# A change to a kernel

A Trainium2 kernel in raw Bass. Each change is traced through the code before it is run; then its result is given, and at the end why.

## The inputs

The reference program's inputs, by name, type and shape:

~~~text
x: float32 [8, 256, 1024]
itok_B_0_2: int32 [8]
itok_B_0_23: int32 [8]
L0_cond_W: float32 [1024, 1024]
L0_cond_lora_A: float32 [5, 1024, 32]
L0_cond_lora_B_w: float32 [1024, 32]
L1_cond_W: float32 [1024, 1024]
L1_cond_b: float32 [1024]
L1_cond_lora_As: float32 [32, 1024, 16]
L1_cond_lora_Bs: float32 [32, 16, 1024]
~~~

## The kernel

This version passes the check below.

~~~python
from contextlib import ExitStack
import concourse.bass as bass
from concourse import mybir
ACT = mybir.ActivationFunctionType
ALU = mybir.AluOpType
F32 = mybir.dt.float32
F32R = mybir.dt.float32r
NC = 4
T = 512
NK = 8
NO = 8
R = 32
NB = 7
NR = 4
NZ = 2
WARM = 9
SCALE = (16.0 / 32.0, 32.0 / 16.0)
def pe_program():
    prog, pos = [], 0.0
    tile_end, la_end, start = {}, {}, {}
    def put(entry, cost):
        nonlocal pos
        prog.append(entry)
        pos += cost
    for ph in range(2 * NC):
        start[ph] = pos
        first = 4 if ph == 0 else 0
        mains = [(o, k) for k in range(NK) for o in range(first)]
        mains += [(o, k) for o in range(first, NO) for k in range(NK)]
        at_a = NK * max(first, 1) - 1
        waiting, ready = [], None
        for i, (o, k) in enumerate(mains):
            for j in range(3):
                put(("mm", ph, o, k, j), 1)
            if i == at_a:
                for n in range(NK):
                    for j in range(2):
                        put(("la", ph, n, j), 1)
                la_end[ph] = pos
                ready = i + 4
            if k == NK - 1:
                waiting.append(o)
            if ready is not None and i >= ready:
                for x in waiting:
                    put(("lb", ph, x), 1)
                    tile_end[ph * NO + x] = pos
                waiting = []
        assert not waiting
    return prog, tile_end, la_end, start
def bass_two_lora_layers(nc, x, labels, w0, a0, b0, w1, bias, a1, b1, out):
    prog, tile_end, la_end, start = pe_program()
    w_d = (w0, w1)
    items = []
    for k in range(NK):
        items += [("x", 0, k), ("w", 0, k, 0)]
    items.insert(5, ("a", 0))
    items += [("b", 0, 0), ("b", 0, 1)]
    items += [("w", 0, k, 1) for k in range(NK)]
    items += [("w", 1, k, h) for h in range(2) for k in range(NK)]
    items = [((0.78 * n - 1.8) / 0.216, it) for n, it in enumerate(items)]
    early = len(items)
    assert items[-1][0] < start[1]
    for c in range(NC):
        s0, s1 = start[2 * c], start[2 * c + 1]
        items.append((s1 - 60, ("a", 2 * c + 1)))
        items += [(s1 + 12 + 4 * h, ("b", 2 * c + 1, h)) for h in range(2)]
        if c + 1 < NC:
            items += [(s1 + 20 + 6 * k, ("x", c + 1, k)) for k in range(NK)]
            items.append((s1 + 90, ("a", 2 * c + 2)))
    items.sort(key=lambda e: e[0])
    number = {it: n for n, (_, it) in enumerate(items)}
    slot_of = [n % (NR + NZ) if n < early else n % NR for n in range(len(items))]
    last_in = [max([m for m in range(n) if slot_of[m] == slot_of[n]], default=None) for n in range(len(items))]
    ctx = ExitStack()
    with ctx:
        def sb(name, shape, dt):
            return ctx.enter_context(nc.sbuf_tensor(name, shape, dt))
        def sem(name):
            return ctx.enter_context(nc.semaphore(name))
        wh = [sb(f"wh{l}", [128, NK, 1024], F32R) for l in range(2)]
        wl = [sb(f"wl{l}", [128, NK, 1024], F32R) for l in range(2)]
        vh = [sb(f"vh{l}", [128, NK, T], F32R) for l in range(2)]
        vl = [sb(f"vl{l}", [128, NK, T], F32R) for l in range(2)]
        astk = sb("astk", [128, 2, NK, 4, R], F32R)
        bstk = [sb(f"bstk{l}", [128, 1024], F32R) for l in range(2)]
        pstk = sb("pstk", [128, T], F32R)
        slots = [sb(f"raw{i}", [128, 512], F32) for i in range(NR + NZ)]
        raw = [slots[i] for i in slot_of]
        zt = slots[NR:]
        bias_t = sb("bias_t", [128, NO], F32)
        label_t = sb("label_t", [1, 16], mybir.dt.int32)
        ps = [ctx.enter_context(nc.psum_tensor(f"ps{i}", [128, 512], F32)) for i in range(8)]
        pl = ps[7]
        s_raw = [sem(f"s_raw{i}") for i in range(NR + NZ)]
        s_con = sem("s_con")
        s_lab = sem("s_lab")
        s_hi = sem("s_hi")
        s_lo = sem("s_lo")
        s_mm = sem("s_mm")
        s_la = sem("s_la")
        s_ph = sem("s_ph")
        s_w0 = sem("s_w0")
        s_w1 = sem("s_w1")
        s_az = sem("s_az")
        s_pl = sem("s_pl")
        s_t = sem("s_t")
        s_y = sem("s_y")
        s_yh = sem("s_yh")
        s_ev = sem("s_ev")
        s_zo = [sem(f"s_zo{i}") for i in range(NZ)]
        def dmas(it):
            return {"x": 1, "w": 1, "a": 2}.get(it[0]) or (1 if it[1] % 2 == 0 else 8)
        landed, total = [], [0] * (NR + NZ)
        for n, (_, it) in enumerate(items):
            total[slot_of[n]] += 16 * dmas(it)
            landed.append(total[slot_of[n]])
        def wait_raw(eng, n):
            eng.wait_ge(s_raw[slot_of[n]], landed[n])
        def raw_a(n, l):
            r = R if l == 0 else R // 2
            return raw[n][:, 0:2 * NK * r].rearrange("p (b k r) -> p b k r", b=2, k=NK)
        def tile_of(ph, o):
            return ph * NO + o
        sp, act, dve = [], [], []
        label = {}
        def read_labels(ph):
            def emit(eng):
                if ph == 0:
                    eng.wait_ge(s_lab, 16)
                c, l = divmod(ph, 2)
                top = (4, 31)[l]
                for b in range(2):
                    i = 8 * l + 2 * c + b
                    label[ph, b] = eng.value_load(label_t[:, i:i + 1], min_val=0, max_val=top)
            return emit
        def load(n, it):
            def emit(eng):
                if last_in[n] is not None:
                    eng.wait_ge(s_lo, last_in[n] + 1)
                slot, done = raw[n], s_raw[slot_of[n]]
                if it[0] == "x":
                    eng.dma_start(slot[:, :], x[it[1], it[2]]).then_inc(done, 16)
                elif it[0] == "w":
                    eng.dma_start(slot[:, :], w_d[it[1]][it[2], it[3]]).then_inc(done, 16)
                elif it[0] == "a":
                    l = it[1] % 2
                    dst = raw_a(n, l)
                    for b in range(2):
                        src = (a0, a1)[l][bass.ds(label[it[1], b], 1)].rearrange("s p f -> (s p) f")
                        eng.dma_start(dst[:, b].rearrange("p k r -> p (k r)"), src).then_inc(done, 16)
                elif it[1] % 2 == 0:
                    eng.dma_start(slot[:, :], b0[it[2]].unsqueeze(0).to_broadcast([4, R, 512])).then_inc(done, 16)
                else:
                    for b in range(2):
                        src = b1[bass.ds(label[it[1], b], 1), it[2]].rearrange("s r f -> (s r) f")
                        for q in range(4):
                            p = q * R + b * R // 2
                            eng.dma_start(slot[p:p + R // 2, :], src).then_inc(done, 16)
            return emit
        def parts(n, it):
            if it[0] == "x":
                return raw[n][:, :], vh[0][:, it[2], :], vl[0][:, it[2], :], 1.0
            if it[0] == "w":
                o = slice(512 * it[3], 512 * (it[3] + 1))
                return raw[n][:, :], wh[it[1]][:, it[2], o], wl[it[1]][:, it[2], o], 1.0
            l = it[1] % 2
            o = slice(512 * it[2], 512 * (it[2] + 1))
            return raw[n][:, :], bstk[l][:, o], bstk[l][:, o], SCALE[l]
        def a_groups(n, l):
            if l == 0:
                return [(raw_a(n, l).rearrange("p b k r -> p (b k) r"),
                         astk[:, :, :, :, :].rearrange("p b k q r -> p (b k) q r"))]
            r = R // 2
            return [(raw_a(n, l)[:, b], astk[:, b, :, :, b * r:(b + 1) * r]) for b in range(2)]
        def high(n, it):
            def emit(eng):
                wait_raw(eng, n)
                if it[0] == "x" and it[1] > 0:
                    eng.wait_ge(s_ev, tile_of(2 * it[1] - 1, 0))
                if it[0] == "b" and it[1] > 1:
                    eng.wait_ge(s_mm, tile_of(it[1] - 1, 0))
                if it[0] != "a":
                    src, hi, _, scale = parts(n, it)
                    eng.activation(hi, src, ACT.Copy, scale=scale).then_inc(s_hi, 1)
                    return
                if it[1] > 0:
                    eng.wait_ge(s_la, it[1])
                else:
                    eng.wait_ge(s_w1, 1)
                if it[1] % 2:
                    eng.wait_ge(s_az, it[1] // 2 + 1)
                for src, dst in a_groups(n, it[1] % 2):
                    m, r = src.shape[1], src.shape[2]
                    ins = eng.activation(dst[:, :, 0:3, :], src.unsqueeze(2).to_broadcast([128, m, 3, r]), ACT.Copy)
                ins.then_inc(s_hi, 1)
            return emit
        def lows(n, it):
            def emit(eng):
                eng.wait_ge(s_hi, n + 1)
                if it[0] == "a":
                    for src, dst in a_groups(n, it[1] % 2):
                        ins = eng.tensor_tensor(dst[:, :, 3, :], src, dst[:, :, 0, :].bitcast(F32), ALU.subtract)
                    ins.then_inc(s_lo, 1)
                    return
                src, hi, lo, scale = parts(n, it)
                if it[0] != "b":
                    eng.tensor_tensor(lo, src, hi.bitcast(F32), ALU.subtract).then_inc(s_lo, 1)
                    return
                rows = slice(2 * R, 3 * R)
                eng.scalar_tensor_tensor(out=lo[rows], in0=src[rows], scalar=scale, in1=hi[rows].bitcast(F32),
                                         op0=ALU.mult, op1=ALU.subtract).then_inc(s_lo, 1)
            return emit
        for n, (p, it) in enumerate(items):
            if it[0] == "a":
                sp.append((p - 80.1, read_labels(it[1])))
            sp.append((p - 80, load(n, it)))
            act.append((p, high(n, it)))
            dve.append((p + 1.5, lows(n, it)))
        def high_p(ph):
            def emit(eng):
                eng.wait_ge(s_la, ph + 1)
                eng.activation(pstk[:, :], pl[:, :], ACT.Copy).then_inc(s_ph, 1)
            return emit
        def low_p(ph):
            def emit(eng):
                eng.wait_ge(s_ph, ph + 1)
                eng.tensor_tensor(pstk[R:2 * R, :], pl[R:2 * R, :], pstk[R:2 * R, :].bitcast(F32),
                                  ALU.subtract).then_inc(s_pl, 1)
            return emit
        for ph in range(2 * NC):
            act.append((la_end[ph] + 0.5, high_p(ph)))
            dve.append((la_end[ph] + 3.5, low_p(ph)))
        def first_add(g):
            ph, o = divmod(g, NO)
            l = ph % 2
            def emit(eng):
                eng.wait_ge(s_mm, g + 1)
                bank = ps[g % NB]
                if l == 0:
                    eng.tensor_tensor(bank[:, :], bank[:, :], vl[0][:, o, :].bitcast(F32),
                                      ALU.add).then_inc(s_t, 1)
                else:
                    if g == NO:
                        eng.wait_ge(s_con, 16)
                    eng.scalar_tensor_tensor(out=bank[:, :], in0=bank[:, :], scalar=bias_t[:, o:o + 1],
                                             in1=vl[1][:, o, :].bitcast(F32), op0=ALU.add,
                                             op1=ALU.add).then_inc(s_t, 1)
            return emit
        def blocks0(g):
            return (g // (2 * NO)) * NO + g % NO
        def second_add(g):
            ph, o = divmod(g, NO)
            n = blocks0(g)
            def emit(eng):
                eng.wait_ge(s_t, g + 1)
                bank = ps[g % NB]
                if ph % 2 == 0:
                    eng.tensor_tensor(bank[:, :], bank[:, :], vh[0][:, o, :].bitcast(F32),
                                      ALU.add).then_inc(s_y, 1)
                else:
                    if n >= NZ:
                        eng.wait_ge(s_zo[n % NZ], 16 * (n // NZ))
                    eng.tensor_tensor(zt[n % NZ][:, :], bank[:, :], vh[1][:, o, :].bitcast(F32),
                                      ALU.add).then_inc(s_ev, 1)
            return emit
        def high_y(g):
            o = g % NO
            def emit(eng):
                eng.wait_ge(s_y, blocks0(g) + 1)
                eng.activation(vh[1][:, o, :], ps[g % NB][:, :], ACT.Copy).then_inc(s_yh, 1)
            return emit
        def low_y(g):
            o = g % NO
            def emit(eng):
                eng.wait_ge(s_yh, blocks0(g) + 1)
                eng.tensor_tensor(vl[1][:, o, :], ps[g % NB][:, :], vh[1][:, o, :].bitcast(F32),
                                  ALU.subtract).then_inc(s_ev, 1)
            return emit
        def store(g):
            n = blocks0(g)
            def emit(eng):
                eng.wait_ge(s_ev, g + 1)
                eng.dma_start(out[g // (2 * NO), g % NO], zt[n % NZ][:, :]).then_inc(s_zo[n % NZ], 16)
            return emit
        free_at = 0.0
        for g in range(2 * NC * NO):
            e = max(tile_end[g], free_at)
            free_at = e + 8
            dve.append((e + 0.5, first_add(g)))
            dve.append((e + 3.5, second_add(g)))
            if (g // NO) % 2 == 0:
                act.append((e + 6.0, high_y(g)))
                dve.append((e + 8.4, low_y(g)))
            else:
                sp.append((e + 7.0, store(g)))
        for queue in (sp, act, dve):
            queue.sort(key=lambda e: e[0])
        with nc.Block() as block:
            @block.sync
            def _(eng):
                for n, (_, emit) in enumerate(sp):
                    if n == 2:
                        eng.dma_start(label_t[:, :], labels).then_inc(s_lab, 16)
                    if n == 12:
                        eng.dma_start(bias_t[:, :], bias).then_inc(s_con, 16)
                    emit(eng)
                for i in range(NZ):
                    eng.wait_ge(s_zo[i], 16 * (NC * NO // NZ))
            @block.scalar
            def _(eng):
                for _, emit in act:
                    emit(eng)
            @block.vector
            def _(eng):
                eng.memset(astk[:, 0, 0:4].rearrange("p k q r -> p (k q r)").bitcast(F32), 0.0).then_inc(s_w0, 1)
                for _, emit in dve:
                    emit(eng)
            @block.gpsimd
            def _(eng):
                for c in range(NC):
                    eng.wait_ge(s_la, 2 * c + 1)
                    for b in range(2):
                        r = R // 2
                        ins = eng.memset(astk[:, b, :, :, (1 - b) * r:(2 - b) * r].bitcast(F32), 0.0)
                    ins.then_inc(s_az, 1)
            @block.tensor
            def _(eng):
                eng.wait_ge(s_w0, 1)
                for i in range(WARM):
                    ins = eng.matmul(pl[:, :], astk[:, 0, 0].rearrange("p q r -> p (q r)"),
                                     astk[:, 0, 0:4].rearrange("p k q r -> p (k q r)"), start=True, stop=True)
                ins.then_inc(s_w1, 1)
                for entry in prog:
                    kind, ph = entry[0], entry[1]
                    c, l = divmod(ph, 2)
                    if kind == "mm":
                        _, _, o, k, j = entry
                        g = tile_of(ph, o)
                        wn = number["w", l, k, o // 4]
                        if j == 0:
                            if k == 0 and g >= NB:
                                eng.wait_ge(s_ev, g - NB + 1)
                            if c == 0:
                                eng.wait_ge(s_hi, wn + 1)
                            if l == 0:
                                eng.wait_ge(s_hi, number["x", c, k] + 1)
                            else:
                                eng.wait_ge(s_ev, tile_of(ph - 1, k) + 1)
                        elif j == 1 and l == 0:
                            eng.wait_ge(s_lo, number["x", c, k] + 1)
                        elif j == 2 and c == 0:
                            eng.wait_ge(s_lo, wn + 1)
                        w = (wl if j == 2 else wh)[l][:, k, 128 * o:128 * (o + 1)]
                        v = (vl if j == 1 else vh)[l][:, k, :]
                        eng.matmul(ps[g % NB][:, :], w, v, start=(k == 0 and j == 0), stop=False)
                    elif kind == "la":
                        _, _, k, j = entry
                        if k == 0 and j == 0:
                            eng.wait_ge(s_lo, number["a", ph] + 1)
                            if ph:
                                eng.wait_ge(s_pl, ph)
                        for b in range(2):
                            cols = slice(b * T // 2, (b + 1) * T // 2)
                            ins = eng.matmul(pl[:, cols], astk[:, b, k].rearrange("p q r -> p (q r)"),
                                             (vl if j else vh)[l][:, k, cols], start=(k == 0 and j == 0 and b == 0),
                                             stop=(k == NK - 1 and j == 1), skip_group_check=True)
                        if k == NK - 1 and j == 1:
                            ins.then_inc(s_la, 1)
                    else:
                        o = entry[2]
                        eng.wait_ge(s_pl, ph + 1)
                        if l == 1 or c == 0:
                            eng.wait_ge(s_lo, number["b", ph, o // 4] + 1)
                        eng.matmul(ps[tile_of(ph, o) % NB][:, :], bstk[l][:, 128 * o:128 * (o + 1)], pstk[:, :],
                                   start=False, stop=True).then_inc(s_mm, 1)
def kernel(x, itok_B_0_2, itok_B_0_23, L0_cond_W, L0_cond_lora_A, L0_cond_lora_B_w,
           L1_cond_W, L1_cond_b, L1_cond_lora_As, L1_cond_lora_Bs):
    import numpy as np
    import concourse.bacc as bacc
    from concourse.bass_utils import run_bass_kernel_spmd
    def weights(w):
        w = np.asarray(w).reshape(2, 512, NK, 128)
        return np.ascontiguousarray(w.transpose(2, 0, 3, 1))
    def down(a, r):
        a = np.asarray(a)
        n = a.shape[0]
        return np.ascontiguousarray(a.reshape(n, NK, 128, r).transpose(0, 2, 1, 3)).reshape(n, 128, NK * r)
    xs = np.asarray(x).reshape(NC, T, NK, 128)
    lora_b0 = np.asarray(L0_cond_lora_B_w).reshape(2, 512, 32)
    lora_b1 = np.asarray(L1_cond_lora_Bs).reshape(32, 16, 2, 512)
    arrays = {
        "x": np.ascontiguousarray(xs.transpose(0, 2, 3, 1)),
        "labels": np.concatenate([np.asarray(itok_B_0_2), np.asarray(itok_B_0_23)]).reshape(1, 16),
        "w0": weights(L0_cond_W),
        "a0": down(L0_cond_lora_A, 32),
        "b0": np.ascontiguousarray(lora_b0.transpose(0, 2, 1)),
        "w1": weights(L1_cond_W),
        "bias": np.ascontiguousarray(np.asarray(L1_cond_b).reshape(NO, 128).T),
        "a1": down(L1_cond_lora_As, 16),
        "b1": np.ascontiguousarray(lora_b1.transpose(0, 2, 1, 3)),
    }
    nc = bacc.Bacc("TRN2", target_bir_lowering=False, num_devices=1, dynamic_dma_scratch_size=1024)
    args = {n: nc.dram_tensor(f"in_{n}", a.shape, mybir.dt.from_np(a.dtype), kind="ExternalInput").ap()
            for n, a in arrays.items()}
    out = nc.dram_tensor("out_z", (NC, NO, 128, T), F32, kind="ExternalOutput").ap()
    bass_two_lora_layers(nc, **args, out=out)
    r = run_bass_kernel_spmd(nc, [{f"in_{n}": a for n, a in arrays.items()}], core_ids=[0])
    z = np.asarray(r.results[0]["out_z"])
    return np.ascontiguousarray(z.transpose(0, 3, 1, 2)).reshape(8, 256, 1024)
~~~

## The check

Each version is built for the chip and then run in the instruction-level simulator with its race detector on. The run must end, and the outputs must be finite and agree with the reference within bounds. A version can fail by a data race, a semaphore race, a deadlock, NaN or inf, wrong values, a read of memory that it has not written, or a refusal by the build. The simulator fills memory that was never written with NaN and refuses most reads of bytes that still belong to an earlier tile.

## Change 1, to the kernel above

~~~diff
--- before.py
+++ after.py
@@ -56,17 +56,18 @@
     items.insert(5, ("a", 0))
     items += [("b", 0, 0), ("b", 0, 1)]
     items += [("w", 0, k, 1) for k in range(NK)]
-    items += [("w", 1, k, h) for h in range(2) for k in range(NK)]
+    items += [("w", 1, k, 0) for k in range(NK)]
     items = [((0.78 * n - 1.8) / 0.216, it) for n, it in enumerate(items)]
     early = len(items)
     assert items[-1][0] < start[1]
+    items += [(start[1] + 20 + 5 * k, ("w", 1, k, 1)) for k in range(NK)]
     for c in range(NC):
         s0, s1 = start[2 * c], start[2 * c + 1]
         items.append((s1 - 60, ("a", 2 * c + 1)))
         items += [(s1 + 12 + 4 * h, ("b", 2 * c + 1, h)) for h in range(2)]
         if c + 1 < NC:
-            items += [(s1 + 20 + 6 * k, ("x", c + 1, k)) for k in range(NK)]
-            items.append((s1 + 90, ("a", 2 * c + 2)))
+            items += [(s1 + 70 + 6 * k, ("x", c + 1, k)) for k in range(NK)]
+            items.append((s1 + 130, ("a", 2 * c + 2)))
     items.sort(key=lambda e: e[0])
     number = {it: n for n, (_, it) in enumerate(items)}
     slot_of = [n % (NR + NZ) if n < early else n % NR for n in range(len(items))]
~~~

### Trace

1. Hunk by hunk.
   - The early list keeps `("w", 1, k, 0)` only, so the eight `("w", 1, k, 1)` items leave it. `early` and the six-slot rotation shrink.
   - These eight return at `start[1] + 20 + 5 * k`, in four-slot rotation; they touch `raw0..3`, `wh[1]`, `wl[1]`, `s_raw`, `s_hi`, `s_lo`.
   - The `x` items move from `s1 + 20 + 6 * k` to `s1 + 70 + 6 * k`, and `("a", 2 * c + 2)` from `s1 + 90` to `s1 + 130`. This shifts places on the SP, ACT and DVE queues.

2. Numbers. Phase 0 costs 64*3 + 16 + 8 = 216, so `start[1]` = 216 and `start[2]` = 432. Early items: 16 + 1 + 2 + 8 + 8 = 35, numbers 0..34. The last stands at (26.52 - 1.8)/0.216 = 114.4, so the assert holds. After the sort: 35 is a(1) at 156; 36 and 37 are b at 228 and 232; 38..45 are w(1,k,1) at 236..271; 46..53 are x(1,k) at 286..328; 54 is a(2) at 346.

3. Do slots still chain over the change of rotation? Item 35 takes slot 3, last held by 33; 36 takes slot 0 after 30; 37 takes slot 1 after 31; 38 takes slot 2 after 32; 39 takes slot 3 after 35. `last_in` is computed from `slot_of`, and `landed` from the same list. Slots 4 and 5 end with items 34 and 29, whose lows stand near 116 on DVE, while the first `second_add` into `zt[0]` stands at 272.5. That question closes.

4. Could PE read `wh[1]` columns 512..1023 before they are written? For c = 0 it waits on `s_hi` and `s_lo` at `wn + 1`, with `wn` taken from `number`. For k = 0 that is 39. Main 32 of phase 1 stands at 216 + 96 + 16 + 4 = 332, after the item at 236. Closed by those waits; later phases follow on the same PE queue.

5. Could x(1,k) overwrite phase 0 data? `high` waits for `s_ev` at `tile_of(1, 0)` = 8, and `low_y(7)` stands at 216 + 8.4 = 224.4 on DVE. `high` of a(2) waits for `s_la` >= 2, and `la_end[1]` = 256. Both guards hold.

6. Evacuations in phase 1. `at_a` = 7 and `ready` = 11. Tile 8 ends at 216 + 36 + 16 + 1 = 269; tile 9 at 216 + 48 + 16 + 2 = 282; tile 10 at 216 + 72 + 16 + 3 = 307. `free_at` does not push them. Hence `store(8)` is at 276 on SP, and `second_add(10)` at 310.5 on DVE.

7. What does `second_add(10)` wait for? `blocks0(10)` = 2, so `eng.wait_ge(s_zo[n % NZ], 16 * (n // NZ))` asks `s_zo[0]` >= 16. The only source of the first 16 is `store(8)`.

8. What stands before `store(8)` on SP? Loads sit at p - 80: x(1,k) at 206..248, and a(2) at 266, before 276. Load 54 uses slot 54 % 4 = 2; its `last_in` is 50, x(1,4), so it executes `eng.wait_ge(s_lo, 51)`.

9. Where is the 51st increment of `s_lo`? The low of x(1,4) stands at 216 + 70 + 24 + 1.5 = 311.5, behind `second_add(10)` at 310.5. The lows of x(1,0..3) stand at 287.5, 293.5, 299.5 and 305.5, so `s_lo` reaches 50 before that add. Load 53 needs the low of item 49, at 305.5, and passes; load 54 does not.

10. Is there another way out? SP blocks in load 54, so `store(8)` is never issued. DVE blocks in `second_add(10)`, so the low of item 50 never runs. Each engine takes its own instruction stream, and the waits sit in those streams. Only DVE increments `s_lo`, and only `store` increments `s_zo[0]`. The cycle is independent of timing.

11. The old positions for comparison: load of a(2) at 306 - 80 = 226, and the low of x(1,4) at 216 + 20 + 24 + 1.5 = 261.5, ahead of 310.5. That order had no such cycle; moving x by 50 put the low past the add.

12. Remaining places. `read_labels(2)` at 265.9 precedes its load. `("b", 1, h)` still follows a(1). No operand shape or new buffer appears, and no unordered access was found before the block. The forecast is a hang in block 0: SP waiting for `s_lo` >= 51 and DVE waiting for `s_zo[0]` >= 16, certain on every schedule.

Verdict before the run: it deadlocks (chance of passing: 2 in 100).

### Result

The version deadlocked.

~~~text
DeadlockException: Deadlock detected!
simulate(): machine quiescent with 39 timeline(s) still parked — deadlock:
  core 0 I-1044: parked on SemWait { wait: SyncWait { sync_type: semaphore, id: 121, ant_name: Some("s_zo0"), wait_mode: sem_ge_imm, wait_value: Some(16), wait_reg: None }, receive_overhead_ns: 7 }
  core 0 I-1419: parked on SemWait { wait: SyncWait { sync_type: semaphore, id: 111, ant_name: Some("s_la"), wait_mode: sem_ge_imm, wait_value: Some(3), wait_reg: None }, receive_overhead_ns: 35 }
[cut]
~~~

## Trying a fix

Steps 8 to 10 found it. The parked `s_zo0` wait for 16 is `second_add(10)`; the `s_la` wait for 3 is downstream, the Pool memset for `c` = 1. The load of `("a", 2)` must stand behind `store(8)`, so only its position moves.

~~~diff
--- before.py
+++ after.py
@@ -68,5 +68,5 @@
         if c + 1 < NC:
             items += [(s1 + 70 + 6 * k, ("x", c + 1, k)) for k in range(NK)]
-            items.append((s1 + 130, ("a", 2 * c + 2)))
+            items.append((s1 + 160, ("a", 2 * c + 2)))
     items.sort(key=lambda e: e[0])
     number = {it: n for n, (_, it) in enumerate(items)}
~~~

Relative to `s1`, the load moves to 80, behind the first two stores at 60 and 73. Its awaited low stands at 95.5, past an add at 94.5 that the first store releases; the next adds also have their stores. The x loads wait for lows up to 89.5, before that add. Item numbers, slots and counts stay, and the later chunks repeat this. The low at 161.5 still precedes phase 2. A hidden second fault is the remaining risk, and looks small. Chance of passing: 93 in 100.

The patched version passed the check.

The run confirms that the build ends with right values and no race or deadlock; the patched version was not run on a chip. The patch cures the fault and keeps both moves; `("a", 2 * c + 2)` gives up 30 of its lead over the next phase. "must stand behind `store(8)`" is too strong: the low of x(1,4) ahead of `second_add(10)` would also break the cycle. Later chunks take the same line.

## Why change 1 failed

The deciding rule comes from the code: each queue is emitted in sorted order, and a wait holds all that follows it, so with the slots and wait counts as they stand here the sorted positions decide whether the waits of SP and DVE form a circle. In the passing kernel the low of x(1,4) stood at 261.5, ahead of `second_add(10)`. The Trainium skill's architecture page gives each engine its own instruction stream, and its page on hangs lists unsatisfiable waits as a cause, so a chip would hang too (not run).

The trace in hindsight. The forecast was right. Steps 7 to 10 decided it and hold when recounted, as do 226 and 261.5 in step 11. Step 3 puts the lows of items 34 and 29 both near 116, but that of item 29 stands at 96.4 + 1.5 = 97.9. It is still far ahead of 272.5, so nothing rests on it. The message does not print the SP wait on `s_lo`, which rests on the code. The patched version changed only the position of `("a", 2 * c + 2)` and passed, which bears out the cycle and shows no second fault.

To carry over. When queue positions of loads move in a kernel with statically sorted engine streams, check for each load that waits on a slot whether the instruction freeing that slot stands behind a wait for a store, or for anything else, that is queued after the load on the load's own queue.
